# A change to a kernel

A Trainium2 kernel in raw Bass. Each change is traced through the code before it is run; then its result is given, and at the end why.

## The reference

~~~python
import numpy as np
import jax
import jax.numpy as jnp
def _softmax(x, axis=-1):
    return jax.nn.softmax(x, axis=axis)
def _gelu(x):
    return jax.nn.gelu(x, approximate=True)
def _silu(x):
    return jax.nn.silu(x)
def _sigmoid(x):
    return jax.nn.sigmoid(x)
def _layernorm(x, axis=-1, eps=1e-05):
    m = jnp.mean(x, axis=axis, keepdims=True)
    v = jnp.var(x, axis=axis, keepdims=True)
    return (x - m) / jnp.sqrt(v + eps)
def _scatter_add(tgt, idx, src, axis=0):
    return tgt.at[idx].add(src)
def _segment_sum(src, seg, n):
    return jax.ops.segment_sum(src, seg, n)
kernel_name = 'mk_gnn_resnorm_d2_gnn_r8_599f3b'
def setup_inputs(seed: int=0):
    np.random.seed(seed)
    _w = jnp.asarray
    def _rec_inputs():
        import jax
        import jax.numpy as jnp
        _gk = jax.random.key(seed)
        x = -0.0005121 + 1.001 * jax.random.normal(jax.random.fold_in(_gk, 1), (12500, 64), jnp.float32)
        src = jax.random.randint(jax.random.fold_in(_gk, 2), (200000,), 0, 12500, jnp.int32)
        dst = jax.random.randint(jax.random.fold_in(_gk, 3), (200000,), 0, 12500, jnp.int32)
        _o = jnp.argsort(dst, stable=True)
        src = src[_o]
        dst = dst[_o]
        return (x, src, dst)
    x, src, dst = _rec_inputs()
    def _L0_gnn_setup():
        import jax, jax.numpy as jnp
        import numpy as np
        N, E, D, H = (6250, 100000, 64, 4)
        NEG_SLOPE = 0.2
        EPS = 1e-16
        def _gat(x, src, dst, W, att_src, att_dst, bias, n):
            xw = (x @ W).reshape(n, H, D)
            a_src = jnp.einsum('nhc,hc->nh', xw, att_src)
            a_dst = jnp.einsum('nhc,hc->nh', xw, att_dst)
            logits = jax.nn.leaky_relu(a_src[src] + a_dst[dst], NEG_SLOPE)
            m = jax.ops.segment_max(logits, dst, num_segments=n)
            ex = jnp.exp(logits - m[dst])
            s = jax.ops.segment_sum(ex, dst, num_segments=n)
            alpha = ex / (s[dst] + EPS)
            msg = xw[src] * alpha[..., None]
            out = jax.ops.segment_sum(msg, dst, num_segments=n)
            return out.mean(axis=1) + bias
        key = jax.random.key(seed)
        ks = jax.random.split(key, 16)
        sc = 1.0 / np.sqrt(D)
        inp = {'x': jax.random.normal(ks[0], (N, D), jnp.float32), 'edge_index': jax.random.randint(ks[1], (2, E), 0, N, jnp.int64)}
        for i, tag in ((2, '1'), (9, '2')):
            inp['W' + tag] = jax.random.normal(ks[i], (D, H * D), jnp.float32) * sc
            inp['att_src' + tag] = jax.random.normal(ks[i + 1], (H, D), jnp.float32) * sc
            inp['att_dst' + tag] = jax.random.normal(ks[i + 2], (H, D), jnp.float32) * sc
            inp['b' + tag] = jnp.zeros((D,), jnp.float32)
            inp['lW' + tag] = jax.random.normal(ks[i + 3], (D, D), jnp.float32) * sc
            inp['lb' + tag] = jnp.zeros((D,), jnp.float32)
        return inp
    _L0_gnn_all = _L0_gnn_setup()
    _L0_gnn_in = {k: v for k, v in _L0_gnn_all.items() if k in ('W1', 'att_src1', 'att_dst1', 'b1', 'lW1', 'lb1', 'W2', 'att_src2', 'att_dst2', 'b2', 'lW2', 'lb2')}
    del _L0_gnn_all
    def _L1_gnn_setup():
        import jax, jax.numpy as jnp
        import numpy as np
        N_NODES = 6250
        N_EDGES = 100000
        IN_C = 64
        key = jax.random.key(seed)
        ks = jax.random.split(key, 7)
        c2 = 2 * IN_C
        return {'features': jax.random.normal(ks[0], (N_NODES, IN_C), dtype=jnp.float32), 'W_lin': jax.random.normal(ks[1], (c2, c2), dtype=jnp.float32) / np.sqrt(c2), 'b_lin': jax.random.normal(ks[2], (c2,), dtype=jnp.float32) * 0.01, 'W_out': jax.random.normal(ks[3], (IN_C, c2), dtype=jnp.float32) / np.sqrt(c2), 'b_out': jax.random.normal(ks[4], (IN_C,), dtype=jnp.float32) * 0.01, 'src': jax.random.randint(ks[5], (N_EDGES,), 0, N_NODES, dtype=jnp.int32), 'dst': jax.random.randint(ks[6], (N_EDGES,), 0, N_NODES, dtype=jnp.int32)}
    _L1_gnn_all = _L1_gnn_setup()
    _L1_gnn_in = {k: v for k, v in _L1_gnn_all.items() if k in ('W_lin', 'b_lin', 'W_out', 'b_out')}
    del _L1_gnn_all
    return {'x': x, 'src': src, 'dst': dst, 'L0_gnn_W1': _L0_gnn_in['W1'], 'L0_gnn_att_src1': _L0_gnn_in['att_src1'], 'L0_gnn_att_dst1': _L0_gnn_in['att_dst1'], 'L0_gnn_b1': _L0_gnn_in['b1'], 'L0_gnn_lW1': _L0_gnn_in['lW1'], 'L0_gnn_lb1': _L0_gnn_in['lb1'], 'L0_gnn_W2': _L0_gnn_in['W2'], 'L0_gnn_att_src2': _L0_gnn_in['att_src2'], 'L0_gnn_att_dst2': _L0_gnn_in['att_dst2'], 'L0_gnn_b2': _L0_gnn_in['b2'], 'L0_gnn_lW2': _L0_gnn_in['lW2'], 'L0_gnn_lb2': _L0_gnn_in['lb2'], 'L1_gnn_W_lin': _L1_gnn_in['W_lin'], 'L1_gnn_b_lin': _L1_gnn_in['b_lin'], 'L1_gnn_W_out': _L1_gnn_in['W_out'], 'L1_gnn_b_out': _L1_gnn_in['b_out']}
def reference(x, src, dst, L0_gnn_W1, L0_gnn_att_src1, L0_gnn_att_dst1, L0_gnn_b1, L0_gnn_lW1, L0_gnn_lb1, L0_gnn_W2, L0_gnn_att_src2, L0_gnn_att_dst2, L0_gnn_b2, L0_gnn_lW2, L0_gnn_lb2, L1_gnn_W_lin, L1_gnn_b_lin, L1_gnn_W_out, L1_gnn_b_out):
    import jax
    import jax.numpy as jnp
    def _L0_gnn_ref(x, edge_index, W1, att_src1, att_dst1, b1, lW1, lb1, W2, att_src2, att_dst2, b2, lW2, lb2):
        import jax, jax.numpy as jnp
        import numpy as np
        N, E, D, H = (6250, 100000, 64, 4)
        NEG_SLOPE = 0.2
        EPS = 1e-16
        def _gat(x, src, dst, W, att_src, att_dst, bias, n):
            xw = (x @ W).reshape(n, H, D)
            a_src = jnp.einsum('nhc,hc->nh', xw, att_src)
            a_dst = jnp.einsum('nhc,hc->nh', xw, att_dst)
            logits = jax.nn.leaky_relu(a_src[src] + a_dst[dst], NEG_SLOPE)
            m = jax.ops.segment_max(logits, dst, num_segments=n)
            ex = jnp.exp(logits - m[dst])
            s = jax.ops.segment_sum(ex, dst, num_segments=n)
            alpha = ex / (s[dst] + EPS)
            msg = xw[src] * alpha[..., None]
            out = jax.ops.segment_sum(msg, dst, num_segments=n)
            return out.mean(axis=1) + bias
        src, dst = (edge_index[0], edge_index[1])
        n = x.shape[0]
        h = _gat(x, src, dst, W1, att_src1, att_dst1, b1, n) + (x @ lW1 + lb1)
        h = jax.nn.relu(h)
        out = _gat(h, src, dst, W2, att_src2, att_dst2, b2, n) + (h @ lW2 + lb2)
        return out
    def _L1_gnn_ref(features, W_lin, b_lin, W_out, b_out, src, dst):
        import jax, jax.numpy as jnp
        import numpy as np
        N_NODES = 6250
        N_EDGES = 100000
        IN_C = 64
        n_nodes = features.shape[0]
        ef = jnp.concatenate([features[src], features[dst]], axis=-1)
        att = jax.nn.relu(ef @ W_lin.T + b_lin)
        mx = jax.ops.segment_max(att, dst, num_segments=n_nodes)
        ex = jnp.exp(att - mx[dst])
        den = jax.ops.segment_sum(ex, dst, num_segments=n_nodes)
        alpha = ex / den[dst]
        new_features = jax.ops.segment_sum(alpha * ef, dst, num_segments=n_nodes)
        return new_features @ W_out.T + b_out
    edge_index = jnp.stack([src, dst])
    x = _layernorm(x + _L0_gnn_ref(x, edge_index, L0_gnn_W1, L0_gnn_att_src1, L0_gnn_att_dst1, L0_gnn_b1, L0_gnn_lW1, L0_gnn_lb1, L0_gnn_W2, L0_gnn_att_src2, L0_gnn_att_dst2, L0_gnn_b2, L0_gnn_lW2, L0_gnn_lb2), axis=-1)
    x = _layernorm(x + _L1_gnn_ref(x, L1_gnn_W_lin, L1_gnn_b_lin, L1_gnn_W_out, L1_gnn_b_out, src, dst), axis=-1)
    return x
_drawn_inputs = setup_inputs
def setup_inputs(seed=0):
    import zlib
    import numpy as np
    out = dict(_drawn_inputs(seed))
    spreads = {'L0_gnn_b1': (0.0, 0.1),
     'L0_gnn_lb1': (0.0, 0.1),
     'L0_gnn_b2': (0.0, 0.1),
     'L0_gnn_lb2': (0.0, 0.1)}
    factors = {'L0_gnn_att_dst1': 2.94,
     'L0_gnn_att_dst2': 18.5,
     'L1_gnn_b_lin': 64.0,
     'L1_gnn_b_out': 7.598}
    for name, (base, spread) in spreads.items():
        noise = np.random.default_rng([zlib.crc32(name.encode()), seed]).standard_normal(out[name].shape)
        drawn = base * np.exp(spread * noise) if base else spread * noise
        out[name] = jnp.asarray(drawn.astype(out[name].dtype))
    for name, factor in factors.items():
        out[name] = (out[name] * factor).astype(out[name].dtype)
    return out
~~~

## The kernel

This version passes the check below. Parts that the changes do not touch are left out, as marked.

~~~python
import math
from contextlib import ExitStack
from dataclasses import dataclass
import concourse.bass as bass
from concourse import mybir
F32 = mybir.dt.float32
I32 = mybir.dt.int32
BF16 = mybir.dt.bfloat16
ALU = mybir.AluOpType
ACT = mybir.ActivationFunctionType
AX = mybir.AxisListType
P = 128
RING = 6
@dataclass(frozen=True)
class Unit:
# ... lines 16 to 26 left out
    def plus(self, d):
        return Unit(self.q + (self.s + d) // RING, (self.s + d) % RING)
    def below(self, u):
        return isinstance(self.q, int) and self.u < u
    def at_least(self, u):
        return isinstance(self.q, int) and self.u >= u
def unit(u):
    return Unit(u // RING, u % RING)
def build(nc, x, src, dst, W1, att_src1, att_dst1, b1, lW1, lb1, W2, att_src2, att_dst2, b2, lW2, lb2,
          W_lin, b_lin, W_out, b_out, out):
    N, D = x.shape
    E = src.shape[0]
    H = att_src1.shape[0]
# ... lines 40 to 42 left out
    NU = -(-E // UE)
# ... lines 44 to 46 left out
    W, HALO = 112, 48
    LO = [0, 3, 10, 16, 23, 30, 37, 44, 52, 59, 66, 74]
    HI = [13, 22, 32, 41, 50, 59, 68, 77, 85, 94, 103, 112]
    SUBS = [h - l for l, h in zip(LO, HI)]
# ... lines 51 to 59 left out
    XP, XB = 112, 112
    XREST = N - XP * (XB - 1)
    assert 64 <= XREST < XP and NT >= N + W
    GW, OW = D + 1 + H, H + D
    HALF = 72
    QUAD = 32
# ... lines 66 to 69 left out
    NEG = -1e30
    OUTSIDE, BEFORE = 20000, -5
    ALPHA_EPS, LN_EPS, SLOPE, DEN_MIN = 1e-16, 1e-5, 0.2, 1e-30
# ... lines 73 to 75 left out
    XGROUPS = [(b, min(b + 6, XB)) for b in range(0, XB, 6)]
# ... lines 77 to 81 left out
        before = p * (each * len(range(c.s, NU, RING)) - (each - tail if (NU - 1) % RING == c.s else 0))
# ... lines 83 to 94 left out
    with ctx:
        mem, x_prep, first, prep, late, banks = [ExitStack() for _ in range(6)]
        def sb(name, shape, dt=F32):
            return mem.enter_context(nc.sbuf_tensor(name, shape, dt))
# ... lines 99 to 104 left out
        def sb_late(name, shape, dt=F32):
            return late.enter_context(nc.sbuf_tensor(name, shape, dt))
        def ps(name, shape):
            return banks.enter_context(nc.psum_tensor(name, shape, F32))
        def sem(name):
            return ctx.enter_context(nc.semaphore(name))
# ... lines 111 to 130 left out
        eps = sb("eps", [P, 1])
# ... lines 132 to 134 left out
        w_heads = [sb(f"w_heads{l}", [D + 1, H, D + 1]) for l in (1, 2)]
# ... lines 136 to 149 left out
        end_at = sb("end_at", [P, 2], I32)
        pad_i = sb("pad_i", [P, 11], I32)
        idx_now = sb("idx_now", [P, RING, G], I32)
# ... lines 153 to 158 stand in the diff
        fifth = sb("fifth", [P, 2 * G * H])
        leaky = sb("leaky", [P, 2 * G * H])
        logit = sb("logit", [P, G * H])
        share_prev = sb("share_prev", [P, H])
# ... lines 163 to 175 stand in the diff
        x_bias = sb_x("x_bias", [XP, OW])
        x_bias2 = sb_x("x_bias2", [XP, D])
# ... lines 178 to 188 left out
        row_out = [sb_over_x(f"row_out{k}", [W, D]) for k in range(2)]
# ... lines 190 to 223 left out
        own3 = [sb_late(f"own3{k}", [W, 2 * D]) for k in range(RING)]
        row3 = [sb_late(f"row3{k}", [W, 4 * D]) for k in range(2)]
        rel_run = sb_late("rel_run", [P, NU, G])
        idx_run = sb_late("idx_run", [P, NU, G], I32)
        prev_run = sb_late("prev_run", [P, 2, NU])
        hot3 = [sb_late(f"hot3{k}", [P, G, W]) for k in range(2)]
# ... lines 230 to 236 stand in the diff
        g_dst = sb_late("g_dst", [P, 3])
        g_src = sb_late("g_src", [P, 1], I32)
# ... lines 239 to 268 left out
        bank_t, bank_e, bank_s = psum[:, 0:1024], psum[:, 1024:2560], psum[:, 2560:3072]
# ... lines 270 to 273 left out
        fronts_of_three = bank_t[0:G * H, 0:3 * P]
        front = fronts_of_three[:, P - HALO:2 * P + HALO]
        added = bank_t[:, 512:512 + 2 * G * H].rearrange("p (j k h) -> p j k h", k=2, h=H)
        added_flat = bank_t[:, 512:512 + 2 * G * H]
        own_at = bank_t[:, 640:640 + 3 * G * H].rearrange("p (j i h) -> p j i h", i=3, h=H)
        ps_t = psum[:, 0:2 * LONG]
        added3 = psum[:, 1024:1024 + G * D].rearrange("p (j c) -> p j c", c=D)
        extra3 = psum[0:W, 1024 + G * D:1024 + G * D + D]
        middle = psum[:, 2048:2048 + G * D].rearrange("p (j c) -> p j c", c=D)
        summed = bank_s[0:D + 1, 0:H * W].rearrange("p (h w) -> p h w", h=H)
# ... lines 284 to 289 stand in the diff
        late.close()
        first.close()
# ... lines 292 to 332 left out
        first_in = [sem(f"first_in{s}") for s in range(RING)]
        rows_in = [sem(f"rows_in{s}") for s in range(RING)]
        own_in = [sem(f"own_in{k}") for k in range(RING)]
# ... lines 336 to 356 left out
        den_step = sem("den_step")
        mix_ready = sem("mix_ready")
        low_step = sem("low_step")
        mean_ready = sem("mean_ready")
        out_made = sem("out_made")
# ... lines 362 to 368 stand in the diff
        row_copied = sem("row_copied")
        extra_made = sem("extra_made")
        row_kept_a = sem("row_kept_a")
        row_kept_v = sem("row_kept_v")
# ... lines 373 to 420 left out
        rows_g = rows[:, 0:RING * G * HALF].rearrange("p (c w) -> p c w", w=HALF)
# ... lines 422 to 427 left out
        sums_end = sums_last.rearrange("p (h w) -> p h w", h=H)
        share_end = over[:, :, :].rearrange("p c d -> p (c d)")[:, 0:LASTC * H * SUB]\
# ... lines 430 to 437 stand in the diff
        def units(eng, end=NU):
            for u in range(RING):
                yield Unit(u // RING, u % RING)
            with eng.Fori(1, (NU - RING) // RING) as q:
                for s in range(RING):
                    yield Unit(q, s)
            for u in range((NU - RING) // RING * RING, end):
                yield Unit(u // RING, u % RING)
# ... lines 446 to 448 left out
        NCH = -(-E // P)
        GB = NX // P
        CH = (H, H, D)
        SW = (H * (D + 1), H * (D + 1), 2 * D)
# ... lines 453 to 477 left out
        def general_block_io(sp, p, b, n_rows):
# ... lines 479 to 484 left out
            if p == 0:
                sp.dma_start(tab[1][bass.ds(P * b, P), HALF:HALF + GW], g_row[:, 0:GW]).then_inc(g_block_out, 16)
                sp.dma_start(tab[1][bass.ds(P * b, P), 0:OW], g_row_o[:, 0:OW]).then_inc(g_block_out, 16)
# ... lines 488 to 515 left out
        def general_vector(dve):
# ... lines 517 to 523 left out
            def chunk(p, c):
# ... lines 525 to 530 left out
                nc.vector.tensor_scalar(g_at[:, :], g_dst[:, 0:1], float(N - 1), 2.0, ALU.min, ALU.mult).then_inc(g_marked, 1)
# ... lines 532 to 535 left out
                nc.vector.tensor_tensor(g_to[:, :], g_skip[:, :], g_dst[:, 0:1], ALU.add).then_inc(g_staged, 1)
                nc.vector.tensor_scalar(g_new[:, :], g_on[:, :], -1.0, -NEG, ALU.add, ALU.mult).then_inc(g_cut, 1)
                dve.wait_ge(g_turned, n + 1)
                nc.vector.tensor_scalar(g_same[:, :], bank_t[:, 0:P], g_dst[:, 0:1], None, ALU.is_equal).then_inc(g_cut, 1)
                dve.wait_ge(g_cut, 3 * n + 2)
                nc.vector.tensor_scalar(g_other[:, :], g_same[:, :], -1.0, -NEG, ALU.add, ALU.mult).then_inc(g_cut, 1)
# ... lines 542 to 551 left out
                done = c * (ch // H) + (2 * NCH if p == 2 else NCH * p)
# ... lines 553 to 589 left out
            def block_row(p, b):
                n, ch = GB * p + b, CH[p]
                dve.wait_ge(g_block_in, 48 * n + 48)
                if p < 2:
                    by_head = g_sum[:, ch:ch + SW[p]].rearrange("p (h x) -> p h x", h=H)
# ... lines 595 to 676 left out
        def general_tensor(pe):
            pe.wait_ge(g_cleared, 16 * 3 * GB)
            for p in range(3):
                ch, sw = CH[p], SW[p]
                with pe.Fori(0, NCH) as c:
# ... lines 682 to 686 left out
                    done = c * (ch // H) + (2 * NCH if p == 2 else NCH * p)
# ... lines 688 to 733 left out
        def _(sp):
# ... lines 735 to 787 left out
            for k, (e0, e1) in enumerate(XPARTS):
                done = len([g for g in XGROUPS if g[0] < e1])
# ... lines 790 to 938 left out
        def _(dve):
# ... lines 940 to 1043 left out
            for g, (e0, e1) in enumerate(XGROUPS):
# ... lines 1045 to 1049 left out
                made = (bank_s if g % 2 else bank_c)[0:XP, 0:m * HALF].rearrange("p (b c) -> p b c", b=m)
# ... lines 1051 to 1069 left out
            done = 1
# ... lines 1071 to 1102 left out
            nc.vector.tensor_scalar(apart[0:1, 0:LAST - HALO], apart[0:1, 0:LAST - HALO], 0.5, None, ALU.is_lt,
                                    ALU.add, accum_out=outside[0:1, 8:9]).then_inc(test_step, 1)
# ... lines 1105 to 1116 left out
            nc.vector.tensor_reduce(outside_n[:, :], bank_c[0:1, 0:12], AX.X, ALU.add).then_inc(test_step, 1)
# ... lines 1118 to 1131 left out
            def runs_of_edges():
                for i in range(RUNS):
                    for k in range(RUNS):
                        to, at = slice(QUAD * i, QUAD * i + QUAD), slice(QUAD * k, QUAD * k + QUAD)
                        cs, js = slice(k, G, RUNS), slice(G // RUNS * i, G // RUNS * i + G // RUNS)
                        nc.vector.tensor_copy(idx_run[to, 0:FULL, cs], idx_all[at, 0:FULL, js]).then_inc(runs_made, 1)
# ... lines 1138 to 1144 left out
            def segment_most(p, n, c, parts):
                dve.wait_ge(cut_in[c.k], cuts_loaded(p, c))
                for cuts, values, running, _ in parts:
                    done = nc.vector.tensor_tensor_scan(running, cuts[:, 0:-1], values, NEG, ALU.add, ALU.max)
                done.then_inc(upto_ready, 1)
                dve.wait_ge(upto_ready, n + 1)
                for cuts, _, running, to in parts:
                    span = running.shape[1]
                    done = nc.vector.tensor_tensor_scan(to[:, span - 1:HALO - 1:-1], cuts[:, span:HALO:-1],
                                                        running[:, span - 1:HALO - 1:-1], NEG, ALU.add, ALU.max)
                done.then_inc(most_ready, 1)
            def first_most(p, c):
                dve.wait_ge(front_ready, NU * p + c.u + 1)
                r = chunks(c) * H
                segment_most(p, NU * p + c.u, c, [(cut[c.k][0:r, :], front[0:r, :], upto[0:r, :], most[0:r, 0:SPAN])])
            def logits(n, c):
                m = chunks(c)
                w = 2 * m * H
                dve.wait_ge(added_ready, n + 1)
                nc.vector.tensor_reduce(a_dst[:, 0:m * H], own_at[:, 0:m, :, :].rearrange("p j i h -> p j h i"), AX.X, ALU.add)\
                    .then_inc(leaky_step, 1)
                dve.wait_ge(leaky_step, 4 * n + 1)
                nc.vector.tensor_tensor(added[:, 0:m, :, :], added[:, 0:m, :, :],
                                        a_dst[:, 0:m * H].rearrange("p (j h) -> p j h", h=H).unsqueeze(2)
                                        .to_broadcast([P, m, 2, H]), ALU.add).then_inc(leaky_step, 1)
                dve.wait_ge(leaky_step, 4 * n + 2)
                nc.vector.tensor_scalar(fifth[:, 0:w], added_flat[:, 0:w], SLOPE, None, ALU.mult).then_inc(leaky_step, 1)
                dve.wait_ge(leaky_step, 4 * n + 3)
                nc.vector.tensor_tensor(leaky[:, 0:w], fifth[:, 0:w], added_flat[:, 0:w], ALU.max).then_inc(leaky_step, 1)
                dve.wait_ge(leaky_step, 4 * n + 4)
                both = leaky[:, 0:w].rearrange("p (j k h) -> p j k h", k=2, h=H)
                nc.vector.tensor_tensor(logit[:, 0:w // 2].rearrange("p (j h) -> p j h", h=H), both[:, :, 0, :], both[:, :, 1, :],
                                        ALU.subtract).then_inc(logit_ready, 1)
            def split_own(p, c, step):
# ... lines 1179 to 1185 left out
                if step == 1:
                    nc.vector.tensor_tensor(left, at, parts[k][:, 0:H], ALU.subtract).then_inc(own_split, 1)
# ... lines 1188 to 1192 left out
            def shares(n, c):
                to, to_prev = share_of(c)
                if not (isinstance(n, int) and n == 0):
                    dve.wait_ge(sums_ready, n - 1 if c.at_least(NU - 1) else n)
                if not c.below(1):
                    nc.vector.tensor_scalar(to_prev[:, :], prob[1 - c.k][:, G - 1, :], prev_all[:, bass.ds(c.u, 1)],
                                            None, ALU.mult).then_inc(share_ready, 1)
# ... lines 1200 to 1203 left out
                last = c.at_least(NU - 1)
                for k in range(1 if last else 3):
                    j0, w = THIRD * k, WIDE[k]
                    j1 = min(j0 + THIRD, chunks(c))
                    nc.vector.tensor_tensor(
                        to[:, j0:j1, :, 0:w], hot[c.k][:, j0:j1, 0:w].unsqueeze(2).to_broadcast([P, j1 - j0, H, w]),
# ... lines 1210 to 1220 stand in the diff
                nc.vector.reciprocal(inv[:, :], den[:, :]).then_inc(den_step, 1)
                dve.wait_ge(den_step, 6 * n + 3)
# ... lines 1223 to 1239 stand in the diff
                dve.wait_ge(own_in[c.s], landed(p, c, 2, 2))
                if p == 0 and not c.below(1):
                    dve.wait_ge(row_made, n)
# ... lines 1243 to 1254 stand in the diff
                    dve.wait_ge(extra_made, n + 1)
                    nc.vector.tensor_tensor(row[c.k][:, 0:OW], extra[:, H:2 * H + D], own[c.s][:, OW:2 * OW], ALU.add)\
                        .then_inc(row_kept_v, 1)
                else:
# ... lines 1259 to 1265 stand in the diff
                for u in range(2):
                    for step in range(4):
# ... lines 1268 to 1271 left out
                first_most(p, unit(0))
                logits(NU * p, unit(0))
                for c in units(dve, TAIL):
# ... lines 1275 to 1296 left out
                row_front(p, a.plus(-1))
                first_most(p, b)
                if p == 1:
                    row_norm(a.plus(-1))
                logits(n + 1, b)
                shares(n + 1, b)
                row_rest(p, a.plus(-1))
                row_front(p, a)
# ... lines 1305 to 1329 stand in the diff
            def edge_means(m):
                dve.wait_ge(sums_ready, 2 * NU + m + 1)
                nc.vector.tensor_scalar(low[:, :], summed3[D:2 * D, :], DEN_MIN, None, ALU.max).then_inc(low_step, 1)
                dve.wait_ge(low_step, 2 * m + 1)
                nc.vector.reciprocal(low[:, :], low[:, :]).then_inc(low_step, 1)
                dve.wait_ge(low_step, 2 * m + 2)
                nc.vector.tensor_tensor(mean[0:D, :], summed3[0:D, :], low[:, :], ALU.mult).then_inc(mean_ready, 1)
# ... lines 1337 to 1349 stand in the diff
                                        col_no3.unsqueeze(1).to_broadcast([P, m, W]), ALU.is_equal)\
                    .then_inc(hot_ready, 1)
# ... lines 1352 to 1435 left out
        def _(act):
# ... lines 1437 to 1441 left out
            act.dma_start(x_bias[:, H:OW], b1.partition_broadcast(XP)).then_inc(weights1_in, 16)
            act.dma_start(x_bias2[:, :], lb1.partition_broadcast(XP)).then_inc(weights1_in, 16)
            act.wait_ge(prep_step, 2)
            for i in range(2):
                act.dma_start(w_pair[D * i:D * i + D, HALF * i + H:HALF * i + OW], lW1).then_inc(weights1_in, 16)
# ... lines 1447 to 1451 left out
            for k in range(3):
                nc.scalar.activation(idx_all[:, 0:P, 4 * k:4 * k + 4].rearrange("p u j -> p j u"),
                                     bank_e[:, 512 * k:512 * k + 512].rearrange("p (j u) -> p j u", j=4),
                                     ACT.Identity, bias=ones[:, 0:1], scale=2.0).then_inc(idx_made, 1)
            act.wait_ge(src_turned, 4)
            nc.scalar.activation(idx_all[:, P:NU, :].rearrange("p u j -> p j u"),
                                 bank_h[:, 0:G * LASTC].rearrange("p (j u) -> p j u", j=G),
                                 ACT.Identity, bias=ones[:, 0:1], scale=2.0).then_inc(idx_made, 1)
# ... lines 1460 to 1479 left out
            def one_hots_turned(p, c):
                n, k = NU * p + c.u, c.k
                act.wait_ge(rel_in[k], loads(p, c))
                if not (p == 0 and c.below(1)):
                    act.wait_ge(hot_t_ready, n)
                e = P * chunks(c)
                nc.scalar.activation(away[:, 0:e], rel_t[k][:, 0:e], ACT.Abs, bias=minus_row[0:W, 0:1]).then_inc(away_ready, 1)
                act.wait_ge(away_ready, n + 1)
                nc.scalar.activation((hot_b if p < 2 else hot_t)[k][:, 0:e], away[:, 0:e], ACT.Relu, bias=ones[0:W, 0:1], scale=-1.0)\
                    .then_inc(hot_t_ready, 1)
                if not c.at_least(NU - 2):
                    fetch_edges(act, p, c.plus(2))
            def strip_of(p, c):
                n, at = NU * p + c.u, G * c.s
                a_src = rows_g[:, :, D + 1:GW]
                act.wait_ge(rows_in[c.s], rest_landed(p, c))
                act.wait_ge(first_in[c.s], first_landed(p, c))
                if not (p == 0 and c.below(1)):
                    act.wait_ge(strip_used, n)
                if not c.below(1):
                    before = G * c.plus(-1).s + G - 1
                    nc.scalar.activation(strip[:, 0, :], a_src[:, before, :], ACT.Copy).then_inc(strip_ready, 1)
                else:
                    act.sem_inc(strip_ready, 1)
                m = chunks(c)
                nc.scalar.activation(strip[:, 1:m + 1, :], a_src[:, at:at + m, :], ACT.Copy).then_inc(strip_ready, 1)
                if not c.at_least(NU - 1):
                    act.wait_ge(first_in[c.plus(1).s], first_landed(p, c.plus(1)))
                    nc.scalar.activation(strip[:, G + 1, :], a_src[:, G * c.plus(1).s, :], ACT.Copy)\
# ... lines 1509 to 1528 stand in the diff
                    to, at = slice(QUAD * i, QUAD * i + QUAD), slice(QUAD * k, QUAD * k + QUAD)
                    nc.scalar.activation(idx_run[to, FULL, c:c + 1], idx_all[at, FULL, j:j + 1], ACT.Copy).then_inc(runs_made, 1)
                    nc.scalar.activation(rel_run[to, FULL, c:c + 1], rel_all[at, FULL, j:j + 1], ACT.Identity,
                                         bias=lo_c[at, j:j + 1]).then_inc(runs_made, 1)
            def raise_logits(p, c):
                act.wait_ge(logit_ready, NU * p + c.u + 1)
                m = chunks(c)
                nc.scalar.activation(prob[c.k][:, 0:m, :], logit[:, 0:m * H].rearrange("p (j h) -> p j h", h=H), ACT.Exp)\
                    .then_inc(prob_ready, 1)
            def keep_sums(p, c):
                act.wait_ge(sums_ready, NU * p + c.u + 1)
                w = HI[chunks(c) - 1]
                nc.scalar.activation(sums_kept_in(c)[:, :, 0:w], summed[:, :, 0:w], ACT.Copy).then_inc(sums_kept, 1)
            def row_turn(p, c):
                act.wait_ge(row_turned, NU * p + c.u + 1)
                nc.scalar.activation(turned[0:D, 0:W], row_t_of(c), ACT.Copy).then_inc(row_copied, 1)
            def row_rest(p, c):
                n = NU * p + c.u
                if p == 0:
                    act.wait_ge(row_kept_v, n + 1)
                    nc.scalar.activation(row[c.k][:, HALF + D + 1:HALF + GW], extra[:, 0:H], ACT.Copy).then_inc(row_kept_a, 1)
                else:
                    act.wait_ge(extra_made, n + 1)
                    nc.scalar.activation(row3[c.k][:, 3 * D:4 * D], extra[:, 0:D], ACT.Copy)
                    nc.scalar.activation(row3[c.k][:, 0:D], extra[:, D:2 * D], ACT.Copy, scale=-1.0).then_inc(row_kept_a, 1)
# ... lines 1554 to 1564 left out
            for p in range(2):
# ... lines 1566 to 1574 left out
                for c in units(act, TAIL):
# ... lines 1576 to 1588 left out
                    if not c.below(1):
                        row_front(p, c.plus(-1))
                a, b, c, d = [unit(u) for u in range(TAIL, NU)]
                row_turn(p, a.plus(-2))
                keep_sums(p, a.plus(-1))
                row_rest(p, a.plus(-2))
                one_hots_turned(p, c)
                row_front(p, a.plus(-1))
                strip_of(p, b)
                keep_sums(p, a)
# ... lines 1599 to 1622 stand in the diff
                alone = c.at_least(NU - 1)
                run_len, span = run_of(c)
                act.wait_ge(ends_turned, 2 * c.u + (2 if alone else 3))
                both = ps_t[:, 0:2 * span].rearrange("p (j e) -> p j e", j=2)
                for i in range(RUNS):
                    here = slice(QUAD * i, QUAD * i + QUAD)
                    other, of, scale = slice(QUAD * i - QUAD, QUAD * i), c, 1.0
                    if i == 0:
                        other, scale = slice(P - QUAD, P), 0.0 if c.below(1) else 1.0
# ... lines 1632 to 1634 left out
                    other, of, scale = slice(QUAD * i + QUAD, QUAD * i + 2 * QUAD), c, 1.0
                    if i == RUNS - 1:
                        other, scale = slice(0, QUAD), 0.0 if alone else 1.0
# ... lines 1638 to 1649 left out
            for c in units(act):
# ... lines 1651 to 1655 left out
                nc.scalar.activation(middle[:, 0:m, :], logit3[:, 0:m, :], ACT.Exp).then_inc(prob_ready, 1)
                nc.scalar.activation(prob3[k][:, 0:m, D:2 * D], logit3[:, 0:m, :], ACT.Exp).then_inc(prob_kept, 1)
                if not c.at_least(NU - 1):
                    keep_beside(c.plus(1))
                if not c.at_least(NU - RING):
                    stage_indices(p, c.plus(RING))
# ... lines 1662 to 1669 stand in the diff
            with act.If(act.value_load(flag[0:1, 0:1], min_val=0, max_val=1) > 0):
                general[3](act)
        @block.tensor
        def _(pe):
            pe.wait_ge(consts_ready, 5)
            pe.wait_ge(src_cast, 2)
            for k in range(3):
                for j in range(4 * k, 4 * k + 4):
                    turn = nc.tensor.transpose(bank_e[:, P * j:P * j + P], src_f[:, P * j:P * j + P], ident[:, :])
# ... lines 1679 to 1707 left out
            for g, (e0, e1) in enumerate(XGROUPS):
# ... lines 1709 to 1714 left out
                for i in range((e1 - e0) // 2):
                    made = nc.tensor.matmul((bank_s if g % 2 else bank_c)[0:XP, w * i:w * i + w],
                                            x_t[g % 2][:, XP * i:XP * i + XP], w_pair[:, :], start=True, stop=True)
                made.then_inc(coef_made, 1)
# ... lines 1719 to 1724 left out
            def raw_coefs(u):
# ... lines 1726 to 1735 left out
                for r in range(3 * u, 3 * u + 3):
# ... lines 1737 to 1739 left out
                    for i in range(4):
                        at = H * (4 * (r - 3 * u) + i)
                        made = nc.tensor.matmul(raw_bank[u][:, at:at + H], raw_t[r % 2][:, P * i:P * i + P],
                                                w_pair[0:D, OW:OW + H], start=True, stop=True)
                    made.then_inc(coef_made, 1)
# ... lines 1745 to 1762 left out
            def fronts(p, c):
                n = NU * p + c.u
                cells = strip[:, :, :].rearrange("p j h -> p (j h)")
                m = chunks(c)
                pe.wait_ge(strip_ready, 3 * n + 3)
                pe.sem_inc(go, 1)
                for i in range(3):
                    done = nc.tensor.transpose(fronts_of_three[0:m * H, P * i:P * i + P], cells[:, H * i:H * i + m * H],
                                               ident[:, :])
                done.then_inc(front_ready, 1)
                nc.tensor.matmul(added[:, 0:m, 0, :], ident[:, :], strip[:, 1:m + 1, :], start=False, stop=False,
                                 skip_group_check=True).then_inc(strip_used, 1)
            def mosts(n, c):
                m = chunks(c)
                pe.wait_ge(most_ready, n + 1)
                nc.tensor.matmul(added[:, 0:m, 1, :], most[0:m * H, HALO:HALO + P], ident[0:m * H, 0:m * H],
                                 start=False, stop=True, skip_group_check=True).then_inc(added_ready, 1)
            def sums_of(n, c):
# ... lines 1781 to 1790 left out
                for j in range(chunks(c)):
                    if j % THIRD == 0:
                        pe.wait_ge(share_ready, 4 * n + 2 + j // THIRD)
                    done = nc.tensor.matmul(summed[:, :, LO[j]:HI[j]], rows_g[:, at + j, 0:D + 1], of[:, j, :, 0:SUBS[j]],
                                            start=not opened, stop=j == chunks(c) - 1, skip_group_check=True)
                    opened = True
                done.then_inc(sums_ready, 1)
            def heads(p, n, c):
# ... lines 1799 to 1807 stand in the diff
                pe.sem_inc(go, 1)
                nc.tensor.transpose(row_t_of(c), row[c.k][:, HALF:HALF + D] if p == 0 else row3[c.k][:, 2 * D:3 * D], ident[0:W, 0:W])\
                    .then_inc(row_turned, 1)
            def extend_row(p, c):
                pe.wait_ge(row_copied, NU * p + c.u + 1)
                if not (p == 0 and c.below(1)):
                    pe.wait_ge(row_kept_v, NU * p + c.u)
                    pe.wait_ge(row_kept_a, NU * p + c.u)
                if p == 0:
                    nc.tensor.matmul(extra[:, 0:2 * H + D], turned[:, 0:W], w_next[:, :], start=True, stop=True)\
                        .then_inc(extra_made, 1)
                else:
                    nc.tensor.matmul(extra[:, :], turned[:, 0:W], w_edge[:, :], start=True, stop=True)\
                        .then_inc(extra_made, 1)
            for p in range(2):
# ... lines 1823 to 1838 left out
                n = NU * p + TAIL
                own_part(p, b)
                extend_row(p, a.plus(-2))
                heads(p, n - 1, a.plus(-1))
                sums_of(n, a)
                fronts(p, b)
                mosts(n + 1, b)
                turn_row(p, a.plus(-1))
                extend_row(p, a.plus(-1))
# ... lines 1848 to 1868 stand in the diff
            def own_part3(c):
                n, k = 2 * NU + c.u, c.k
# ... lines 1871 to 1874 left out
                if not c.below(3):
                    pe.wait_ge(pre_ready, c.u - 2)
                for j in range(chunks(c)):
                    done = nc.tensor.matmul(added3[:, j, :], hot_t[k][:, P * j:P * j + P], own3[c.s][:, 0:D],
                                            start=True, stop=True)
                done.then_inc(own3_ready, 1)
            def sums3(c):
# ... lines 1882 to 1891 left out
                for j in range(chunks(c)):
                    done = nc.tensor.matmul(summed3, prob3[k][:, j, :], hot3[k][:, j, :],
                                            start=not opened, stop=j == chunks(c) - 1, skip_group_check=True)
                    opened = True
                done.then_inc(sums_ready, 1)
            def last_mix(m):
                pe.wait_ge(mean_ready, m + 1)
                nc.tensor.matmul(extra3, mean[:, :], w_last[:, :], start=True, stop=True).then_inc(out_made, 1)
# ... lines 1900 to 1930 left out
~~~

## The check

Each version is built for the chip and then run in the instruction-level simulator with its race detector on. The run must end, and the outputs must be finite and agree with the reference within bounds. A version can fail by a data race, a semaphore race, a deadlock, NaN or inf, wrong values, a read of memory that it has not written, or a refusal by the build. The simulator fills memory that was never written with NaN and refuses most reads of bytes that still belong to an earlier tile. The race detector takes semaphore waits and drains, with what follows from them, as order. Queue order serves between TensorE's matmuls and transposes, except in the row-tile case below; on another engine it does not order a compute instruction's write after an earlier compute instruction's read, whatever the distance. It also counts as data races, when nothing orders them, two engines on one PSUM bank and 32-partition quadrant, reads included; two matmuls from different row tiles of one tiling mode into one bank and quadrant; and two Pool instructions in which different Q7 cores both read or both write the same 16 partitions, the cores being counted from each operand's start partition. A wait on an engine's compute instruction covers its earlier compute instructions. Most reads of SBUF or PSUM bytes last written under another tensor's name are refused, padding included.

## Change 1, to the kernel above

~~~diff
--- before.py
+++ after.py
@@ -153,6 +153,7 @@
         own = [sb(f"own{k}", [W, 2 * HALF]) for k in range(RING)]
         cut = [sb(f"cut{k}", [P, SPAN + 1], BF16) for k in range(2)]
         strip = sb("strip", [P, G + 2, H])
+        spare = sb("spare", [P, 2])
         parts = [sb(f"parts{k}", [W, 3 * H], BF16) for k in range(2)]
         parts_left = sb("parts_left", [W, H])
         a_dst = sb("a_dst", [P, G * H])
@@ -163,13 +164,13 @@
         share_prev_end = sb("share_prev_end", [P, H])
         den = sb("den", [W, H])
         inv = sb("inv", [W, H])
-        has = sb("has", [W, 2])
+        has = sb("has", [W, RING])
         turned = sb("turned", [D + 1, P])
         row = [sb(f"row{k}", [W, 2 * HALF]) for k in range(2)]
-        stat = sb("stat", [W, 6])
-        mean_var = sb("mean_var", [W, 2])
-        log_var = sb("log_var", [W, 1])
-        inv_std = sb("inv_std", [W, 1])
+        stat = [sb(f"stat{k}", [W, 6]) for k in range(2)]
+        mean_var = [sb(f"mean_var{k}", [W, 2]) for k in range(2)]
+        std = sb("std", [W, 2])
+        inv_std = sb("inv_std", [W, 2])
         mean = sb("mean", [D + 1, W])
         x_in_sb = sb_x("x_in_sb", [XP, XB * D])
         x_tab = sb_x("x_tab", [XP, 2 * XPART, 2 * HALF])
@@ -230,7 +231,7 @@
         outer = [sb_late(f"outer{k}", [P, 2, 4 * QUAD]) for k in range(3)]
         low = sb_late("low", [D, W])
         sums = sb_late("sums", [D + 1, H, W])
-        mix = sb_late("mix", [W, D])
+        mix = [sb_late(f"mix{k}", [W, D]) for k in range(2)]
         SMAX = H + H * (D + 1)
         g_dst_i = sb_late("g_dst_i", [P, 2], I32)
         g_prev_i = sb_late("g_prev_i", [P, 1], I32)
@@ -284,6 +285,7 @@
         summed3 = bank_c[:, 0:W]
         col_no3 = bank_c[:, 256:256 + W]
         mixed = bank_h[0:W, 0:H * (D + 1)].rearrange("p (h c) -> p h c", h=H)
+        mixed_end = bank_e[0:W, 1088:1088 + H * (D + 1)].rearrange("p (h c) -> p h c", h=H)
         row_t = bank_h[0:D, 384:384 + W]
         extra = bank_c[0:W, 0:3 * D]
         banks.close()
@@ -362,7 +364,8 @@
         pre_ready = sem("pre_ready")
         stat_ready = sem("stat_ready")
         stats_ready = sem("stats_ready")
-        log_ready = sem("log_ready")
+        std_ready = sem("std_ready")
+        exp_back = sem("exp_back")
         inv_std_ready = sem("inv_std_ready")
         row_made = sem("row_made")
         row_turned = sem("row_turned")
@@ -430,8 +433,10 @@
             .rearrange("p (j h w) -> p j h w", j=LASTC, h=H)
         def share_of(c):
             return (share_end, share_prev_end) if c.at_least(NU - 1) else (share, share_prev)
+        def mixed_of(c):
+            return mixed_end if c.at_least(NU - 1) else mixed
         def row_t_of(c):
-            return bank_t[0:D, 0:W] if c.at_least(NU - 2) else row_t
+            return bank_t[0:D, 0:W] if c.at_least(NU - 3) else row_t
         def sums_kept_in(c):
             return sums_end if c.at_least(NU - 1) else sums[:, :, :]
         TAIL = NU - 4
@@ -1210,11 +1215,12 @@
                         prob[c.k][:, j0:j1, :].unsqueeze(3).to_broadcast([P, j1 - j0, H, w]), ALU.mult)\
                         .then_inc(share_ready, 3 if last else 1)
             def mean_of_heads(p, n, c):
+                by_head, to = mixed_of(c), mix[c.k]
                 dve.wait_ge(mixed_ready, n + 1)
-                nc.vector.tensor_scalar(den[:, :], mixed[:, :, D], ALPHA_EPS, float(H), ALU.add, ALU.mult)\
+                nc.vector.tensor_scalar(den[:, :], by_head[:, :, D], ALPHA_EPS, float(H), ALU.add, ALU.mult)\
                     .then_inc(den_step, 1)
                 if p == 1:
-                    nc.vector.tensor_scalar(has[:, c.k:c.k + 1], mixed[:, 0, D:D + 1], 0.0, None, ALU.is_gt).then_inc(den_step, 1)
+                    nc.vector.tensor_scalar(has[:, c.s:c.s + 1], by_head[:, 0, D:D + 1], 0.0, None, ALU.is_gt).then_inc(den_step, 1)
                 else:
                     dve.sem_inc(den_step, 1)
                 dve.wait_ge(den_step, 6 * n + 2)
@@ -1223,17 +1229,19 @@
                 for h in range(H):
                     if h:
                         dve.wait_ge(den_step, 6 * n + 3 + h)
-                    nc.vector.scalar_tensor_tensor(out=mix[:, :], in0=mixed[:, h, 0:D], scalar=inv[:, h:h + 1],
-                                                   in1=mix[:, :] if h else own[c.s][:, H:OW], op0=ALU.mult, op1=ALU.add)\
+                    nc.vector.scalar_tensor_tensor(out=to[:, :], in0=by_head[:, h, 0:D], scalar=inv[:, h:h + 1],
+                                                   in1=to[:, :] if h else own[c.s][:, H:OW], op0=ALU.mult, op1=ALU.add)\
                         .then_inc(mix_ready if h == H - 1 else den_step, 1)
-            def norm_stats(m, pre):
-                nc.vector.bn_stats(stat[:, :], pre).then_inc(stat_ready, 1)
+            def norm_stats(m, k):
+                nc.vector.bn_stats(stat[k][:, :], mix[k][:, :]).then_inc(stat_ready, 1)
                 dve.wait_ge(stat_ready, m + 1)
                 dve.sem_inc(go, 1)
-                nc.vector.bn_aggr(mean_var[:, :], stat[:, :]).then_inc(stats_ready, 1)
-            def norm_row(m, pre, to_row, made):
+                nc.vector.bn_aggr(mean_var[k][:, :], stat[k][:, :]).then_inc(stats_ready, 1)
+            def norm_row(m, k, to_row, made):
+                dve.wait_ge(std_ready, m + 1)
+                nc.vector.reciprocal(inv_std[:, k:k + 1], std[:, k:k + 1]).then_inc(inv_std_ready, 1)
                 dve.wait_ge(inv_std_ready, m + 1)
-                nc.vector.tensor_scalar(to_row, pre, mean_var[:, 0:1], inv_std[:, 0:1], ALU.subtract, ALU.mult)\
+                nc.vector.tensor_scalar(to_row, mix[k][:, :], mean_var[k][:, 0:1], inv_std[:, k:k + 1], ALU.subtract, ALU.mult)\
                     .then_inc(made, 1)
             def row_front(p, c):
                 n = NU * p + c.u
@@ -1243,12 +1251,12 @@
                 mean_of_heads(p, n, c)
                 if p == 1:
                     dve.wait_ge(mix_ready, n + 1)
-                    norm_stats(n - NU, mix[:, :])
+                    norm_stats(n - NU, c.k)
             def row_norm(c):
                 n = NU + c.u
                 if not c.below(2):
                     dve.wait_ge(row_stored, 32 * (n - 1))
-                norm_row(c.u, mix[:, :], row3[c.k][:, 2 * D:3 * D], row_made)
+                norm_row(c.u, c.k, row3[c.k][:, 2 * D:3 * D], row_made)
             def row_rest(p, c):
                 n = NU * p + c.u
                 if p == 0:
@@ -1259,7 +1267,7 @@
                     dve.wait_ge(row_kept_a, n + 1)
                     dve.wait_ge(row_made, n + 1)
                     nc.vector.scalar_tensor_tensor(out=row3[c.k][:, D:2 * D], in0=extra[:, 2 * D:3 * D],
-                                                   scalar=has[:, c.k:c.k + 1], in1=row3[c.k][:, 2 * D:3 * D],
+                                                   scalar=has[:, c.s:c.s + 1], in1=row3[c.k][:, 2 * D:3 * D],
                                                    op0=ALU.mult, op1=ALU.add).then_inc(row_kept_v, 1)
             nc.vector.memset(sums_last, 0.0).then_inc(cleared, 1)
             for p in range(2):
@@ -1305,25 +1313,26 @@
                 one_hots(p, c)
                 if p == 1:
                     row_norm(a)
+                first_most(p, c)
                 one_hots(p, d)
                 for step in range(4):
                     split_own(p, d, step)
+                logits(n + 2, c)
                 row_rest(p, a)
-                row_front(p, b)
-                if p == 1:
-                    row_norm(b)
-                first_most(p, c)
-                row_rest(p, b)
-                logits(n + 2, c)
                 shares(n + 2, c)
                 first_most(p, d)
+                row_front(p, b)
                 logits(n + 3, d)
                 shares(n + 3, d)
                 row_front(p, c)
-                if p == 1:
+                if p == 0:
+                    row_rest(p, b)
+                    row_front(p, d)
+                else:
+                    row_norm(b)
+                    row_front(p, d)
+                    row_rest(p, b)
                     row_norm(c)
-                row_front(p, d)
-                if p == 1:
                     row_norm(d)
                 row_rest(p, c)
                 row_rest(p, d)
@@ -1337,13 +1346,13 @@
             def last_stats(m, c):
                 dve.wait_ge(own_in[c.s], landed(2, c, 2, 2))
                 dve.wait_ge(out_made, m + 1)
-                nc.vector.tensor_tensor(mix[:, :], extra3, own3[c.s][:, D:2 * D], ALU.add).then_inc(pre_ready, 1)
+                nc.vector.tensor_tensor(mix[c.k][:, :], extra3, own3[c.s][:, D:2 * D], ALU.add).then_inc(pre_ready, 1)
                 dve.wait_ge(pre_ready, m + 1)
-                norm_stats(NU + m, mix[:, :])
+                norm_stats(NU + m, c.k)
             def last_row(m, c):
                 if not c.below(2):
                     dve.wait_ge(row_stored, 32 * (2 * NU + m - 1))
-                norm_row(NU + m, mix[:, :], row_out[c.k][:, :], row_kept_v)
+                norm_row(NU + m, c.k, row_out[c.k][:, :], row_kept_v)
             def one_hots3(c):
                 m = chunks(c)
                 nc.vector.tensor_tensor(hot3[c.k][:, 0:m, :], of_unit(rel_run, c)[:, 0:m].unsqueeze(2).to_broadcast([P, m, W]),
@@ -1509,20 +1518,24 @@
                         .then_inc(strip_ready, 1)
                 else:
                     act.sem_inc(strip_ready, 1)
-            def deviation(m):
+            def exp_again(m):
+                if not (isinstance(m, int) and m == 0):
+                    act.wait_ge(exp_back, m)
+                nc.scalar.activation(spare[:, 0:1], eps[:, 0:1], ACT.Exp).then_inc(exp_back, 1)
+            def deviation(m, k, then_exp=True):
                 act.wait_ge(stats_ready, m + 1)
-                nc.scalar.activation(log_var[:, :], mean_var[:, 1:2], ACT.Ln, bias=eps[0:W, 0:1]).then_inc(log_ready, 1)
-                act.wait_ge(log_ready, m + 1)
-                nc.scalar.activation(inv_std[:, :], log_var[:, :], ACT.Exp, scale=-0.5).then_inc(inv_std_ready, 1)
+                nc.scalar.activation(std[:, k:k + 1], mean_var[k][:, 1:2], ACT.Sqrt, bias=eps[0:W, 0:1]).then_inc(std_ready, 1)
+                if then_exp:
+                    exp_again(m)
             def row_front(p, c):
                 n = NU * p + c.u
                 if p == 0:
                     act.wait_ge(mix_ready, n + 1)
                     if not c.below(2):
                         act.wait_ge(row_stored, 32 * (n - 1))
-                    nc.scalar.activation(row[c.k][:, HALF:HALF + D], mix[:, :], ACT.Relu).then_inc(row_made, 1)
+                    nc.scalar.activation(row[c.k][:, HALF:HALF + D], mix[c.k][:, :], ACT.Relu).then_inc(row_made, 1)
                 else:
-                    deviation(n - NU)
+                    deviation(n - NU, c.k, not c.at_least(TAIL))
             def last_runs(c):
                 for i in range(RUNS):
                     j, k = (LASTC * i + c) // RUNS, (LASTC * i + c) % RUNS
@@ -1599,24 +1612,37 @@
                 raise_logits(p, b)
                 row_turn(p, a.plus(-1))
                 row_rest(p, a.plus(-1))
+                one_hots_turned(p, d)
                 row_front(p, a)
+                strip_of(p, c)
+                if p == 1:
+                    exp_again(TAIL)
+                keep_sums(p, b)
+                strip_of(p, d)
                 row_turn(p, a)
                 row_rest(p, a)
-                one_hots_turned(p, d)
-                keep_sums(p, b)
-                row_front(p, b)
-                strip_of(p, c)
-                row_turn(p, b)
+                raise_logits(p, c)
+                keep_sums(p, c)
+                if p == 0:
+                    row_front(p, b)
+                    raise_logits(p, d)
+                    row_turn(p, b)
+                    keep_sums(p, d)
+                    row_front(p, c)
+                else:
+                    raise_logits(p, d)
+                    nc.scalar.activation(spare[:, 1:2], eps[:, 0:1], ACT.Sqrt).then_inc(exp_back, 3)
+                    row_front(p, b)
+                    keep_sums(p, d)
+                    row_front(p, c)
+                    row_turn(p, b)
                 row_rest(p, b)
-                raise_logits(p, c)
-                strip_of(p, d)
-                keep_sums(p, c)
-                raise_logits(p, d)
-                keep_sums(p, d)
-                row_front(p, c)
+                if p == 1:
+                    row_front(p, d)
                 row_turn(p, c)
                 row_rest(p, c)
-                row_front(p, d)
+                if p == 0:
+                    row_front(p, d)
                 row_turn(p, d)
                 row_rest(p, d)
             def keep_beside(c):
@@ -1662,8 +1688,8 @@
                 if not c.at_least(NU - 2):
                     one_hots_turned(p, c.plus(2))
                 if not c.below(1):
-                    deviation(NU + c.u - 1)
-            deviation(2 * NU - 1)
+                    deviation(NU + c.u - 1, c.plus(-1).k, not c.at_least(NU - 1))
+            deviation(2 * NU - 1, (NU - 1) % 2, False)
             act.wait_ge(row_stored, 32 * (NU * 3 - 2))
             act.wait_ge(tail_stored, 32)
             act.wait_ge(flag_ready, 1)
@@ -1799,9 +1825,10 @@
                 pe.wait_ge(sums_kept, n + 1)
                 if c.at_least(NU - 1):
                     pe.wait_ge(cleared, 8)
+                elif c.at_least(TAIL):
                     pe.wait_ge(mix_ready, n)
                 for h in range(H):
-                    done = nc.tensor.matmul(mixed[:, h, :], sums_kept_in(c)[:, h, :], w_heads[p][:, h, :], start=True, stop=True)
+                    done = nc.tensor.matmul(mixed_of(c)[:, h, :], sums_kept_in(c)[:, h, :], w_heads[p][:, h, :], start=True, stop=True)
                 done.then_inc(mixed_ready, 1)
             def turn_row(p, c):
                 pe.wait_ge(row_made, NU * p + c.u + 1)
@@ -1848,21 +1875,26 @@
                 heads(p, n, a)
                 own_part(p, c)
                 sums_of(n + 1, b)
+                fronts(p, c)
+                heads(p, n + 1, b)
                 turn_row(p, a)
+                mosts(n + 2, c)
                 extend_row(p, a)
-                heads(p, n + 1, b)
-                fronts(p, c)
-                turn_row(p, b)
-                extend_row(p, b)
-                mosts(n + 2, c)
                 own_part(p, d)
                 fronts(p, d)
                 sums_of(n + 2, c)
                 mosts(n + 3, d)
+                if p == 0:
+                    turn_row(p, b)
                 heads(p, n + 2, c)
+                if p == 0:
+                    extend_row(p, b)
                 sums_of(n + 3, d)
+                heads(p, n + 3, d)
+                if p == 1:
+                    turn_row(p, b)
+                    extend_row(p, b)
                 turn_row(p, c)
-                heads(p, n + 3, d)
                 extend_row(p, c)
                 turn_row(p, d)
                 extend_row(p, d)
~~~

### Trace

Step 1, hunks in order.
- `spare` [P,2] is new. `has` grows to [W,RING]. `stat`, `mean_var` and `mix` become pairs. `log_var` goes, `std` [W,2] appears, and `inv_std` is [W,2].
- `mixed_end = bank_e[0:W, 1088:...]` is a new PSUM view. `log_ready` becomes `std_ready`, and `exp_back` is new.
- `mixed_of` picks `mixed_end` for NU-1. `row_t_of` uses bank_t from NU-3 on.
- DVE: mean, stats and norm are indexed by k; the reciprocal moves to DVE; `has` is indexed by c.s; the tail is reordered.
- ACT: Ln/Exp becomes Sqrt plus dummy Exp; the tail is reordered.
- PE: `mix_ready` is awaited for TAIL..NU-2; the tail is reordered.

Step 2, numbers. G=12, a unit is 1536 edges, and NU = ceil(200000/1536) = 131. TAIL = 127, so a,b,c,d = 127..130. The last unit has 320 edges, so 3 chunks. Slots c.s are 1,2,3,4, and the pairs a/c and b/d share k.

Step 3, is `exp_back` consistent? In p=1, `exp_again(m)` runs for m = 0..126; m=0 skips the wait and each other one waits for m. The count reaches 127. Unit a passes `then_exp` False, and `exp_again(TAIL)` waits 127, giving 128. The dummy Sqrt adds 3, giving 131 = NU. Pass 3's first call is `exp_again(NU)`, waiting 131, which needs every increment. The last two deviations with m=260 and 261 matter: at c.u=130, m=260 has `then_exp` False, and the final call too. Each write to `spare[:, 0:1]` is ordered after the previous one, and `spare[:, 1:2]` is written once. Counts agree.

Step 4, is `eps` readable on all 128 partitions? It is declared [P,1]; its fill is left out. The old `deviation` read only W rows, so this is not shown either way.

Step 5, `std`, `mean_var` and `inv_std`. ACT writes `std[:, k]` for m after `stats_ready` m+1. The same column at m+2 needs reciprocal m finished. In the p=1 tail, DVE runs norm(a), front(b), front(c), norm(b), front(d). Stats of c follow norm(a) and stats of d follow norm(b), and a wait on `stats_ready` covers earlier DVE work. `bn_aggr` of d overwrites `mean_var` that norm(b) reads; between them DVE waits on its own `den_step`, incremented by a later instruction, so the read is covered. ACT's read of `mean_var[k]` ended before `std_ready`, which norm(b) awaited.

Step 6, `mix[k]`. In p=0, d's mean overwrites what the ACT Relu of b read. `dve.wait_ge(row_made, n)` for d requires c's Relu, which follows b's. In p=1, norm(b) reads `mix`, then d writes it after `den_step` 6n+3. Between passes, unit 130 and unit 0 both have k=0; row_rest(0,d) waits `extra_made`, which follows the Relu through turn and extend. `has` slots 1..4 are distinct, so b's flag survives d's front.

Step 7, bank_h. Can heads(b) overwrite `mixed` while DVE reads a? `pe.wait_ge(mix_ready, n)` stops it; the same holds for c against b. Then turn_row(a) writes `row_t` at columns 384 on, in the bank holding b's `mixed`. Could DVE be reading b? DVE does row_rest(a) before row_front(b). In p=0 that waits `extra_made`, in p=1 `row_kept_a`; both follow extend(a), which waited `row_copied`. So PE's transpose and ACT's copy are over. heads(c) follows extend(a), so ACT's read of `row_t` is also over. No collision.

Step 8, bank 0. turn_row(b) now writes bank_t, where `front` sits. It needs `row_made` of b, made after DVE's row_front(b), and that follows first_most(d). The front reads are finished. turn(c) follows extend(b), turn(d) follows extend(c), each behind `row_copied`. logits(d) reads column 512 on, which is bank 1.

Step 9, `mixed_end`. bank_e starts at 1024, so it covers 2112..2371, inside bank 4 (2048..2559), 260 fp32. All four matmuls fit in one bank. Without the `mix_ready` wait it can run while DVE reads c in bank_h, a different bank. Other residents of bank_e in passes 0 and 1 are left out. `middle` uses bank 4 only in pass 3, and ACT gets there after row_rest(d). A shown conflict is absent.

Step 10, deadlock in p=0.
- DVE first_most(c) needs fronts(c), which needs ACT strip_of(c), issued after row_front(a); met.
- PE heads(b) needs keep_sums(b), met once sums(b) is done. turn(a) needs the Relu of a.
- mosts(c) needs most_ready(c). extend(a) needs ACT row_turn(a), behind strip_of(d), which waits `strip_used` from fronts(c), earlier on PE.
- shares(c) needs raise_logits(c), after ACT row_rest(a), which needs DVE row_rest(a), placed before shares(c).
- row_front(b) lets the Relu of b run; turn(b) and heads(c) follow. logits(d) gets mosts(d), placed before turn(b). extend(b) gets row_turn(b) after raise_logits(d). heads(d) gets keep_sums(d).
- DVE row_front(d) wants `row_made` of c; ACT issues it after keep_sums(d), and only stored rows of a are needed. No cycle.

Step 11, deadlock in p=1. PE goes sums(c), mosts(d), heads(c), sums(d), heads(d), turn(b). ACT row_front(b) waits stats of b, which DVE produces before logits(d). keep_sums(d) follows, and heads(d) proceeds. DVE norm(b) gives `row_made`; row_front(d) gets `mixed_ready` of d. ACT turn(b), rest(b), then row_front(d), whose stats exist. row_norm(d) wants rows of b stored; both rest(b) parts are issued before. Completes.

Step 12, buffer reuse in the tail. one_hots_turned(d) overwrites b's hot tile; ACT has just passed row_turn(a-1), whose transpose follows own_part(b) on PE. keep_sums(b) overwrites `sums` after `sums_ready` of b, issued after heads(a); keep_sums(c) likewise after heads(b). raise_logits(d) overwrites `prob[b.k]`, which shares(c) reads as previous; logits(d) comes after shares(c), and ACT waits on it. strip_of(d) waits `strip_used`. All ordered.

Step 13, values. 1/sqrt(var+eps) equals the old exp(-0.5 ln). The Trainium skill, on ScalarE activation LUTs, measures Sqrt within 58 ULP over [1,2) and advises VectorE's reciprocal, as here. Growth is a few hundred bytes per partition; the total cannot be formed.

Step 14, weighing. Nothing printed fails. The riskiest new access is heads(d) into bank 4, whose other users are partly unseen; next is turn_row(a) beside b's `mixed`, closed by row_rest(a) before row_front(b). The forecast is a pass, with residual doubt about unseen bank_e users and the fill of `eps`.

Verdict before the run: it passes the check (chance of passing: 82 in 100).

### Result

The version passed the check. It also gave the right result on a Trainium2 chip.

## Why change 1 passed

A near version gave wrong values:

~~~text
output 0 (12500, 64): relative error 4.548e-02 (under 2e-2 is asked for); farthest at (12356, 61): -2.730470895767212 for -0.5369061231613159
~~~

From that version to this one:

~~~diff
--- before.py
+++ after.py
@@ -165,5 +165,5 @@
         den = sb("den", [W, H])
         inv = sb("inv", [W, H])
-        has = sb("has", [W, 2])
+        has = sb("has", [W, RING])
         turned = sb("turned", [D + 1, P])
         row = [sb(f"row{k}", [W, 2 * HALF]) for k in range(2)]
@@ -1221,5 +1221,5 @@
                     .then_inc(den_step, 1)
                 if p == 1:
-                    nc.vector.tensor_scalar(has[:, c.k:c.k + 1], by_head[:, 0, D:D + 1], 0.0, None, ALU.is_gt).then_inc(den_step, 1)
+                    nc.vector.tensor_scalar(has[:, c.s:c.s + 1], by_head[:, 0, D:D + 1], 0.0, None, ALU.is_gt).then_inc(den_step, 1)
                 else:
                     dve.sem_inc(den_step, 1)
@@ -1268,5 +1268,5 @@
                     dve.wait_ge(row_made, n + 1)
                     nc.vector.scalar_tensor_tensor(out=row3[c.k][:, D:2 * D], in0=extra[:, 2 * D:3 * D],
-                                                   scalar=has[:, c.k:c.k + 1], in1=row3[c.k][:, 2 * D:3 * D],
+                                                   scalar=has[:, c.s:c.s + 1], in1=row3[c.k][:, 2 * D:3 * D],
                                                    op0=ALU.mult, op1=ALU.add).then_inc(row_kept_v, 1)
             nc.vector.memset(sums_last, 0.0).then_inc(cleared, 1)
~~~

In pass 1 the new tail runs `row_norm(b)`, `row_front(p, d)`, then `row_rest(p, b)`. The front of d writes a has flag before the rest of b reads its own. With NU = 131, b is unit 128 and d is unit 130: both have k = 0, but their slots are 2 and 4. `has[:, c.s:c.s + 1]` on the [W, RING] tile therefore keeps b's flags. The old tail did rest(b) before front(d), so two columns were enough there.

The near version differs only in indexing `has` by `c.k`, on a [W, 2] tile. Its rest(b) multiplies `extra[:, 2 * D:3 * D]` by d's flags. Every access to `has` is on the Vector engine, with semaphore waits between b's write, d's write and the rest of b, so no race is reported, and the values stay finite. Unit d holds only 320 edges, roughly 20 nodes at 16 edges per node, so most of its 112 flags are likely 0 and drop a term from b's edge rows. The farthest error, node 12356, fits: b's edges start at 196608, near node 12288, and end near 12384. The rule comes from the code: a value kept in a ring must outlive its last reader.

The trace in hindsight. The forecast was right. Step 6 decided it: `has` slots 1..4 are distinct, "so b's flag survives d's front", which is exactly what the near version breaks. 

Step 9 left bank_e's other users in passes 0 and 1 open, and step 4 left the fill of `eps` open, both for left-out lines. The pass in the simulator and the right result on the chip settle both for this version. The space total in step 13 could not be formed; the build succeeding settles it.

To carry over. When a change moves a later unit's front ahead of an earlier unit's rest, check every small per-unit value, flags included, for how many units are alive between its write and last read. A same-engine overwrite that waits already order gives wrong values without any race message.
